# A change to a kernel

A Trainium2 kernel in raw Bass. Each change is traced through the code before it is run; then its result is given, and at the end why.

## The inputs

From the reference program:

~~~python
kernel_name = 'mk_recurrent_d2_jaxref_r8_273d60'
~~~

The reference program's inputs, by name, type and shape:

~~~text
L0_attn_x: float32 [2, 1024, 128]
L0_attn_w_qkv: float32 [128, 3072]
L0_attn_b_qkv: float32 [3072]
L0_attn_w_out: float32 [1024, 128]
L0_attn_b_out: float32 [128]
L0_ffn_router_w: float32 [128, 16]
L0_ffn_router_bias: float32 [16]
L0_ffn_expert_gate_w: float32 [15, 128, 64]
L0_ffn_expert_up_w: float32 [15, 128, 64]
L0_ffn_expert_down_w: float32 [15, 64, 128]
L0_ffn_conv_w: float32 [64, 128, 3]
L0_ffn_shared_up_w: float32 [128, 64]
L0_ffn_shared_down_w: float32 [64, 128]
L1_attn_gamma: float32 [128]
L1_attn_w_qkv: float32 [128, 3072]
L1_attn_w_out: float32 [1024, 128]
L1_ffn_w1_w: float32 [512, 128]
L1_ffn_w1_s: float32 [512]
L1_ffn_w2_w: float32 [512, 128]
L1_ffn_w2_s: float32 [512]
L1_ffn_h1_w: float32 [512, 512]
L1_ffn_h1_s: float32 [512]
L1_ffn_h2_w: float32 [512, 512]
L1_ffn_h2_s: float32 [512]
L1_ffn_w3_w: float32 [128, 512]
L1_ffn_w3_s: float32 [128]
~~~

## The kernel

This version passes the check below. Parts that the changes do not touch are left out, as marked.

~~~python
import math
from contextlib import ExitStack
import concourse.bass as bass
from concourse import mybir
F32 = mybir.dt.float32
F32R = mybir.dt.float32r
ACT = mybir.ActivationFunctionType
ALU = mybir.AluOpType
AX_X = mybir.AxisListType.X
P = 128
SEQS, LEN = 2, 1024
TOKENS = SEQS * LEN
CH = 512
CHUNKS = TOKENS // CH
# ... lines 15 to 19 left out
TT = CH // P
EXPERTS = 16
EPAIRS = EXPERTS // 2
HALO = 2
# ... lines 24 to 34 left out
KB = 1024
W_QK = 2 * P
W_V = W_QK + P
class Place:
    def __init__(self, nc, ctx, tag=""):
        self.nc, self.ctx, self.tag = nc, ctx, tag
    def sb(self, name, shape, dt=F32):
        return self.ctx.enter_context(self.nc.sbuf_tensor(self.tag + name, shape, dt))
    def ps(self, name, shape):
        return self.ctx.enter_context(self.nc.psum_tensor(self.tag + name, shape, F32))
    def sem(self, name):
        return self.ctx.enter_context(self.nc.semaphore(self.tag + name))
# ... lines 47 to 51 left out
        self.nc, self.at, self.tag = nc, -(-start // 32) * 32, tag
    def sb(self, name, shape, dt=F32):
        t = self.nc.alloc_sbuf_tensor_at(self.tag + name, shape, dt, offset=self.at)
        self.at += -(-4 * math.prod(shape[1:]) // 32) * 32
        return t
class Const:
    pass
def tile(t):
    return slice(t * P, t * P + P)
# ... lines 61 to 74 left out
def first_norm(nc, c, a, x, xn, eps, weights_t, moe_raw, moe_w, sel_raw, sel, w, room, at, banks,
# ... lines 76 to 80 left out
    rb = room.sb("rb", [P, TT, EXPERTS])
# ... lines 82 to 95 left out
    centred, squares = (room.sb(n, [P, SEQS, CH]) for n in ("cen", "sq"))
    norm, inverse = (room.sb(n, [P, 2, TT]) for n in ("norm", "inv"))
    less = room.sb("less", [P, P])
    s_x = [at.sem(f"s_x{i}") for i in range(CHUNKS)]
    s_ident, s_cols, s_wq, s_wo, s_mask, s_bq, s_bk, s_bv, s_pos, s_l, s_raw = (
        at.sem(n) for n in ("s_ident", "s_cols", "s_wq", "s_wo0", "s_mask0", "s_bq", "s_bk", "s_bv", "s_pos", "s_l", "s_raw"))
    s_wkv = [at.sem(f"s_wkv{i}") for i in range(2)]
    s_fill, s_mean, s_cen, s_sq, s_var, s_sd, s_rs, s_spread, s_cur, s_less = (
        at.sem(n + "0") for n in ("s_fill", "s_mean", "s_cen", "s_sq", "s_var", "s_sd", "s_rs", "s_spread", "s_cur", "s_less"))
    s_logits, s_lg, s_whi, s_parts, s_route, s_rex, s_turn, s_wt, s_pad = (
        at.sem(n) for n in ("s_logits", "s_lg", "s_whi0", "s_parts", "s_route", "s_rex", "s_turn", "s_wt", "s_pad"))
# ... lines 107 to 120 left out
    TILES = (slice(0, 1), slice(1, TT))
    bank = [banks[:, n, :] for n in (6, 7)]
# ... lines 123 to 127 left out
    def sync(sp):
# ... lines 129 to 149 left out
        sp.dma_start(rb[:, :, :], a["rb"].rearrange("p (t n) -> p t n", t=TT)).then_inc(s_l, 16)
# ... lines 151 to 159 left out
    def tensor_var(pe, p, to):
        pe.wait_ge(s_sq, p + 1)
        for t in range(TT):
            mm = pe.matmul(to[:, t:t + 1], squares[:, p % 2, tile(t)], c.mean[:, 0:1], start=True, stop=True)
        mm.then_inc(s_var, 1)
    def tensor_spread(pe, p, to):
        for t in range(TT):
            mm = pe.transpose(to[:, tile(t)], inverse[:, p % 2, t:t + 1].to_broadcast([P, P]), c.ident[:, :])
        mm.then_inc(s_spread, 1)
    def tensor_first_mean(pe, p):
        pe.wait_ge(s_x[p], 16)
        for seq in range(SEQS):
            mm = pe.matmul(piece(two_banks[p], p)[:, seq, :], c.mean[:, :], piece(firsts(x), p)[:, seq, :],
                           start=True, stop=True)
        mm.then_inc(s_mean, 1)
    def tensor_first_var(pe, p):
        pe.wait_ge(s_sq, p + 1)
        for seq in range(SEQS):
            for t in range(TT)[TILES[p]]:
                mm = pe.matmul(two_banks[p][:, seq, t:t + 1], squares[:, seq, tile(t)], c.mean[:, 0:1],
                               start=True, stop=True)
        mm.then_inc(s_var, 1)
    def tensor_first_spread(pe, p):
        pe.wait_ge(s_rs, p + 1)
        for seq in range(SEQS):
            for t in range(TT)[TILES[p]]:
                mm = pe.transpose(two_banks[p][:, seq, tile(t)], inverse[:, seq, t:t + 1].to_broadcast([P, P]),
                                  c.ident[:, :])
        mm.then_inc(s_spread, 1)
    def tensor_awake(pe, times):
        for _ in range(times):
            pe.matmul(banks[:, 0, 0:P], c.mean[:, :], c.mean[:, :], start=True, stop=True)
# ... lines 192 to 200 left out
    def tensor_logits(pe, of):
        for t in of:
            first = HALO + t % TT * P
            mm = pe.matmul(bank[0][:, t * EXPERTS:(t + 1) * EXPERTS], xn[:, t // TT, first:first + P], rw[:, :],
# ... lines 205 to 209 left out
    def tensor(pe, i):
# ... lines 211 to 221 left out
        elif i == VAR:
            for p in (2, 3):
                tensor_var(pe, p, bank[0][:, p % 2 * TT:p % 2 * TT + TT])
        elif i in SPREAD:
            pe.wait_ge(s_rs, 3)
# ... lines 227 to 231 left out
        else:
            pe.wait_ge(s_route, ROUTE["lo"])
            k = TURNED[i]
            for t in range(TT):
                mm = pe.transpose(bank[0][:, tile(t)], cm[:, k * TT + t, :], c.ident[:, :])
            mm.then_inc(s_turn, 1)
    def bank_free(pe, i):
# ... lines 239 to 241 left out
        elif i == VAR:
            pe.wait_ge(s_sd, 3)
        elif i in SPREAD:
# ... lines 245 to 247 left out
        elif i in TURNED:
            pe.wait_ge(s_wt, TURNED[i] + 1)
    def scalar_square(act, p):
        act.wait_ge(s_mean, p + 1)
        act.wait_ge(s_cur, 2)
        act.activation(squares[:, p % 2, :], bank[p % 2], ACT.Square).then_inc(s_sq, 1)
        act.activation(centred[:, p % 2, :], bank[p % 2], ACT.Copy).then_inc(s_cen, 1)
    def scalar_table(act):
        act.activation(c.idle[:, :], eps[:, :], ACT.Exp)
    def scalar_begin(act):
        load_queries(act, a, w, s_bq)
        act.wait_ge(s_fill, 1)
        act.activation(norm[:, 0, 0:1], eps[:, :], ACT.Sqrt)
        scalar_first_square(act, 0)
        scalar_first_root(act, 0)
    def scalar_first_square(act, p):
        act.wait_ge(s_cen, p + 1)
        act.activation(piece(squares, p), piece(centred, p), ACT.Square).then_inc(s_sq, 1)
    def scalar_first_root(act, p):
        act.wait_ge(s_var, p + 1)
        act.activation(norm[:, :, TILES[p]], two_banks[p][:, :, TILES[p]], ACT.Sqrt, bias=eps[:, :]).then_inc(s_sd, 1)
    def scalar(act, i):
# ... lines 270 to 272 left out
        elif i == VAR:
            act.wait_ge(s_var, CHUNKS)
            act.activation(norm[:, :, :].rearrange("r p t -> r (p t)"), bank[0][:, 0:2 * TT], ACT.Sqrt, bias=eps[:, :])\
               .then_inc(s_sd, 1)
# ... lines 277 to 279 left out
        elif i in TURNED:
# ... lines 281 to 283 left out
    def vector_norm(dve, p):
        dve.wait_ge(s_spread, p + 1)
        dve.wait_ge(s_cen, p + 1)
        dve.tensor_tensor(xn[:, ORDER[p], HALO:], centred[:, p % 2, :], bank[0], ALU.mult).then_inc(s_cur, 1)
    def vector_first_centre(dve, p):
        dve.wait_ge(s_mean, p + 1)
        dve.tensor_tensor(piece(centred, p), piece(firsts(x), p), piece(two_banks[p], p), ALU.subtract).then_inc(s_cen, 1)
# ... lines 291 to 294 left out
    def vector_inverse(dve, p):
        dve.wait_ge(s_sd, p + 1)
        dve.reciprocal(inverse[:, :, TILES[p]], norm[:, :, TILES[p]]).then_inc(s_rs, 1)
    def vector_first_norm(dve, p):
        dve.wait_ge(s_spread, p + 1)
        dve.tensor_tensor(piece(firsts(xn)[:, :, HALO:], p), piece(centred, p), piece(two_banks[p], p), ALU.mult)\
           .then_inc(s_cur, 1)
    def vector_end(dve, i):
        if i == VAR:
            dve.wait_ge(s_sd, 3)
            dve.reciprocal(inverse[:, :, :], norm[:, :, :]).then_inc(s_rs, 1)
        elif i in SPREAD:
            vector_norm(dve, SPREAD[i])
        elif i == LOGITS:
            dve.wait_ge(s_logits, 1)
            dve.tensor_tensor(lg[:, :, :], bank[0][:, 0:ALL * EXPERTS].rearrange("r (k t n) -> r k (t n)", k=CHUNKS, n=EXPERTS),
                              rb[:, :, :].rearrange("p t n -> p (t n)").unsqueeze(1).to_broadcast([P, CHUNKS, TT * EXPERTS]),
# ... lines 312 to 316 left out
    def vector(dve, i):
# ... lines 318 to 322 left out
        elif i == LOGITS + 2:
# ... lines 324 to 329 left out
            dve.tensor_tensor(pr[:, :, E], ex[:, :, :], wide(rsm), ALU.mult).then_inc(s_route, 1)
# ... lines 331 to 337 left out
        elif i == LOGITS + 6:
            dve.wait_ge(s_route, ROUTE["two_eps"])
            dve.reciprocal(rtwo[:, :], two_eps[:, :]).then_inc(s_route, 1)
            dve.scalar_tensor_tensor(out=wt[:, :, :], in0=rep[:, :, E], scalar=0.0, in1=pr[:, :, E], op0=ALU.is_lt,
                                     op1=ALU.mult).then_inc(s_route, 1)
            dve.wait_ge(s_route, ROUTE["wt"])
            dve.tensor_tensor(cw[:, :, :], wt[:, :, :], wide(rtwo), ALU.mult).then_inc(s_route, 1)
# ... lines 345 to 367 left out
    def gpsimd_begin(pool):
        pool.memset(c.mean[:, :], 1.0 / P)
        pool.memset(eps[:, :], LN_EPS).then_inc(s_fill, 1)
        pool.memset(c.ones[:, :], 1.0)
        pool.memset(xn[:, 0, 0:HALO], 0.0)
        pool.memset(xn[:, HALVES, 0:HALO], 0.0)
# ... lines 374 to 379 left out
        pool.tensor_tensor(less[:, :], c.ident[:, :], c.mean[:, :], ALU.subtract).then_inc(s_less, 1)
    def gpsimd(pool, i):
        if i == 0:
            pool.wait_ge(s_cur, 2)
            pool.tensor_copy(xn[:, 1:CHUNKS:HALVES, 0:HALO], xn[:, 0:CHUNKS:HALVES, CH:CH + HALO])
# ... lines 385 to 409 left out
def head_attention(nc, c, xn, w, f, room, at, banks, s_oc):
# ... lines 411 to 418 left out
    QU = HEADS // UNIT
    UNITS = 3 * QU
# ... lines 421 to 435 left out
    s_bvh = at.sem("s_bvh")
# ... lines 437 to 442 left out
    s_same = at.sem("s_same")
    s_pj, s_q, s_k, s_vo, s_kb = (at.sem(n) for n in ("s_pj", "s_q", "s_k", "s_vo", "s_kb"))
    s_wvhi, s_wvlo, s_xvhi, s_xvlo, s_vst = (at.sem(n) for n in ("s_wvhi", "s_wvlo", "s_xvhi", "s_xvlo", "s_vst"))
    s_vt = [at.sem(f"s_vt{i}") for i in range(2)]
    s_score, s_mul, s_red, s_wide, s_o = (at.sem(n) for n in ("s_score", "s_mul", "s_red", "s_wide", "s_o"))
    s_top, s_sub, s_ex, s_sum, s_rec, s_prob, s_pt, s_ptc, s_y, s_yc = (
        at.sem(n) for n in ("s_top", "s_sub", "s_ex", "s_sum", "s_rec", "s_prob", "s_pt", "s_ptc", "s_y", "s_yc"))
# ... lines 450 to 453 left out
    def tokens_of(b):
        at_token = HALO + b % TT * BLK
        return xn[:, b // TT:CHUNKS:HALVES, at_token:at_token + BLK]
# ... lines 457 to 462 left out
    def wait_tokens(engine, b):
        engine.wait_ge(f.s_cur, 1 if b == 0 else 2 if b < TT else CHUNKS)
    def wait_heads(engine):
        for sem in f.s_wkv:
            engine.wait_ge(sem, 16)
# ... lines 468 to 471 left out
    FIRST, EACH = 2 * QU, UNITS // 2
    def units(i, of):
        all_units = [divmod(FIRST + i * EACH + u, UNITS) for u in of]
        return [(b, u) for b, u in all_units if b < BLOCKS]
    def tensor_project(pe, b, u):
        n = b * UNITS + u
        if u == 0 and b in (0, 1, TT):
# ... lines 479 to 569 left out
    def tensor_begin(pe):
        for u in range(FIRST):
# ... lines 572 to 620 left out
    def vector_same(dve, i, half):
# ... lines 622 to 624 left out
        dve.tensor_tensor(sm[half][:, :, :, :], scores, own_token.to_broadcast([P, SEQS, GROUPS // 2, HD]), ALU.mult)\
# ... lines 626 to 639 left out
    def vector_begin(dve):
        for u in range(FIRST):
# ... lines 642 to 676 left out
    def vector_last(dve):
# ... lines 678 to 687 left out
        dve.tensor_tensor(over_rows(prob[n % 2]), ex[n % 2][:, :, :, :], over_heads(rtotal[n % 2]), ALU.mult)\
# ... lines 689 to 730 left out
    def scalar_exp(act, n):
        act.wait_ge(s_sub, n + 1)
        act.activation(ex[n % 2][:, :, :, :], ex[n % 2][:, :, :, :], ACT.Exp, scale=SCALE).then_inc(s_ex, 1)
# ... lines 734 to 771 left out
    def gpsimd_wide(pool, n, r):
# ... lines 773 to 775 left out
        for seq in range(SEQS):
            t = pt[:, seq, r, :, :].rearrange("r h t -> r t h")
            d = pool.tensor_tensor(wide[r][:, seq, :, :, :],
                                   t.unsqueeze(3).to_broadcast([P, G // 2, HEADS, GROUPS]),
                                   own[:, :].unsqueeze(1).unsqueeze(1).to_broadcast([P, G // 2, HEADS, GROUPS]), ALU.mult)
# ... lines 781 to 803 left out
        pool.wait_ge(f.s_bk, 16 * 2 * SEQS)
        for j in range(QU):
            gpsimd_keys(pool, 0, j)
        gpsimd_tokens(pool, 0)
        pool.wait_ge(s_wvhi, 1)
        pool.tensor_tensor(w.wkv_lo[:, :, HD:P], w.wkv[:, :, HD:P], w.wv_hi[:, :, :].bitcast(F32), ALU.subtract).then_inc(s_wvlo, 1)
        pool.wait_ge(s_same, 1)
    def gpsimd(pool, i):
        n = i - 1
        if i >= 2:
            gpsimd_wide(pool, i - 2, 0)
        if 0 <= n:
            pool.wait_ge(s_top, n + 1)
            pool.tensor_tensor(ex[n % 2][:, :, :, :], sc[n % 2][:, :, :, :], over_heads(top[n % 2]), ALU.subtract)\
                .then_inc(s_sub, 1)
        if i >= 2:
            gpsimd_wide(pool, i - 2, 1)
        if 0 <= n:
            if n >= 2:
                pool.wait_ge(s_pt, n - 1)
            pool.wait_ge(s_rec, n + 1)
            pool.tensor_tensor(over_rows(prob[n % 2]), ex[n % 2][:, :, :, :], over_heads(rtotal[n % 2]), ALU.mult)\
                .then_inc(s_prob, 1)
        if i % 2 and i // 2 + 1 < BLOCKS:
            gpsimd_tokens(pool, i // 2 + 1)
        if i % 2 == 0 and i // 2 + 1 < BLOCKS:
            for j in range(QU):
                gpsimd_keys(pool, i // 2 + 1, j)
        f.gpsimd(pool, i)
    s.sync, s.scalar_begin = sync, scalar_begin
    s.tensor_begin, s.tensor, s.tensor_scores = tensor_begin, tensor, tensor_scores
    s.vector_begin, s.vector, s.vector_last = vector_begin, vector, vector_last
    s.scalar = scalar
    s.gpsimd_begin, s.gpsimd = gpsimd_begin, gpsimd
    s.tensor_outs, s.tensor_turn, s.tensor_y, s.gpsimd_wide = tensor_outs, tensor_turn, tensor_y, gpsimd_wide
    s.scalar_exp, s.scalar_out, s.scalar_turned, s.scalar_y = scalar_exp, scalar_out, scalar_turned, scalar_y
    s.s_mul, s.s_ptc, s.s_oc, s.s_yc = s_mul, s_ptc, s_oc, s_yc
    return s
def experts(nc, c, f, head, x, xn, xr, xr_hi, xr_lo, eps, weights_t, moe_w, sel, at, only, keep):
    s = Const()
    banks = at.banks(*((n, [P, CH]) for n in ("g_ps0", "u_ps0", "g_ps1", "u_ps1", "w_ps0", "w_ps1", "y_ps", "n_ps")))
    g_ps, u_ps, w_ps = ([banks[i][:, :] for i in of] for of in ((0, 2), (1, 3), (4, 5)))
    y_ps, n_ps = (t[:, :] for t in banks[6:])
    x_hi, x_lo = ([only.sb(f"xm_{part}{i}", [P, HALO + CH], F32R) for i in range(2)] for part in ("hi", "lo"))
    sg, su = ([only.sb(f"{n}{i}", [P, CH]) for i in range(2)] for n in ("sg", "su"))
    RING = 4
    h = [only.sb(f"h{i}", [P, CH]) for i in range(RING)]
# ... lines 851 to 873 stand in the diff
            return 0, ()
        return n // EPAIRS - 1, NORMS[slice(*NORMS_AT[n % EPAIRS])] if n % EPAIRS else ()
    def parts(n):
        return n // EPAIRS - 2 if n % EPAIRS == 0 and n >= 2 * EPAIRS else None
    def gates(kn):
        return (n_ps, n_ps) if kn < LAST else (gate[:, :], new[:, :])
    def means(kn):
        return n_ps if kn < CHUNKS - 1 else y_ps
    def scalar_root_table(act):
        act.activation(idle[:, :], eps[:, :], ACT.Sqrt)
    def hi_lo(w, e):
        return [t[:, tile(e)] for t in moe_w[w]]
    now = slice(HALO, HALO + CH)
    def tensor_norm(pe, kn, name):
        if name == "mean":
            pe.wait_ge(s_new, kn + 1)
            pe.matmul(means(kn), c.mean[:, :], x[:, kn, :], start=True, stop=True).then_inc(s_mean, 1)
        elif name == "var":
            pe.wait_ge(s_sq, kn + 1)
            for t in range(TT):
                mm = pe.matmul(n_ps[:, t:t + 1], squares[:, tile(t)], c.mean[:, 0:1], start=True, stop=True)
            mm.then_inc(s_var, 1)
        elif name == "spread":
            pe.wait_ge(s_rs, kn + 1)
            for t in range(TT):
# ... lines 899 to 911 stand in the diff
            mm.then_inc(s_rspread, 1)
    def scalar_norm(act, kn, name):
        if name == "gate":
            if kn == 0:
                act.wait_ge(head.s_yc, head.TURNS)
            elif kn < LAST:
                act.wait_ge(s_xr, kn)
            if kn == LAST:
                act.wait_ge(s_y, ALL)
            else:
                act.wait_ge(s_sum, kn + 1)
            act.activation(gates(kn)[0], y_ps if kn == LAST else res[:, :], ACT.Silu).then_inc(s_gate, 1)
        elif name == "sq":
            act.wait_ge(s_cen, kn + 1)
            act.activation(squares[:, :], centred[:, :], ACT.Square).then_inc(s_sq, 1)
# ... lines 927 to 938 stand in the diff
    def vector_norm(dve, kn, name):
        if name == "sum":
            dve.wait_ge(s_y, (kn + 1) * EPAIRS)
            dve.wait_ge(s_own, kn + 1)
            dve.tensor_tensor(res[:, :], own[:, :], y_ps, ALU.add).then_inc(s_sum, 1)
        elif name == "gated":
            dve.wait_ge(s_gate, kn + 1)
            dve.scalar_tensor_tensor(out=gates(kn)[1], in0=c.y[:, kn * CH:kn * CH + CH], scalar=c.cols[:, 0:1],
                                     in1=gates(kn)[0], op0=ALU.add, op1=ALU.mult).then_inc(s_gated, 1)
        elif name == "new":
            dve.wait_ge(s_gated, kn + 1)
            dve.tensor_tensor(x[:, kn, :], x[:, kn, :], gates(kn)[1], ALU.add).then_inc(s_new, 1)
        elif name == "cen":
            dve.wait_ge(s_mean, kn + 1)
            dve.tensor_tensor(centred[:, :], x[:, kn, :], means(kn), ALU.subtract).then_inc(s_cen, 1)
        elif name == "rs":
            dve.wait_ge(s_sd, kn + 1)
            dve.reciprocal(inverse[:, :], norm[:, :]).then_inc(s_rs, 1)
# ... lines 957 to 964 stand in the diff
            dve.reciprocal(rinverse[:, :], rclip[:, :]).then_inc(s_rrs, 1)
        elif name == "xr":
            dve.wait_ge(s_gcol, 1)
            dve.wait_ge(s_rspread, kn + 1)
            dve.scalar_tensor_tensor(out=xr[:, kn, :], in0=xn[:, kn, now], scalar=gcol[:, :], in1=n_ps,
                                     op0=ALU.mult, op1=ALU.mult).then_inc(s_xr, 1)
        elif name == "xr_lo":
            dve.wait_ge(s_xrhi, kn + 1)
            dve.tensor_tensor(xr_lo[:, kn, :], xr[:, kn, :], xr_hi[:, kn, :].bitcast(F32), ALU.subtract)\
               .then_inc(s_xrlo, 1)
    def tensor_gates(pe, n):
        def product(to, w, e, k, cut, first, last):
            hi, lo = hi_lo(w, e)
            pe.matmul(to, hi, x_hi[k % 2][:, cut], start=first, stop=False)
            pe.matmul(to, lo, x_hi[k % 2][:, cut], start=False, stop=False)
            return pe.matmul(to, hi, x_lo[k % 2][:, cut], start=False, stop=last)
        k, e = n // EPAIRS, n % EPAIRS
        if e == 0:
            pe.wait_ge(s_xlo, k + 1)
        if n == 0:
            pe.wait_ge(f.s_parts, f.PARTS)
        if n == 1:
            pe.wait_ge(head.s_mul, 2 * head.TURNS)
        if n >= 2:
            pe.wait_ge(s_sg, n - 1)
        mm = product(g_ps[n % 2], "wg", e, k, now, True, e < EPAIRS - 1)
        if e == EPAIRS - 1:
            product(g_ps[n % 2], "wc", 0, k, slice(0, CH), False, False)
            mm = product(g_ps[n % 2], "wc", 1, k, slice(1, 1 + CH), False, True)
        mm.then_inc(s_g, 1)
        if n >= 2:
            pe.wait_ge(s_su, n - 1)
        product(u_ps[n % 2], "wu", e, k, now, True, True).then_inc(s_u, 1)
    def tensor_weights(pe, n):
        k, e = n // EPAIRS, n % EPAIRS
        if e == 0 and k:
            pe.wait_ge(s_own, k)
        if n == 1:
            pe.wait_ge(head.s_ptc, head.TURNS)
        if n >= 2:
            pe.wait_ge(s_h, n - 1)
        pe.matmul(w_ps[n % 2], sel[:, tile(e)], weights_t[:, k, :], start=True, stop=True).then_inc(s_w, 1)
    def tensor(pe, n):
        k, e = n // EPAIRS, n % EPAIRS
        after_y = e == 0 and k
        if n < ALL:
            tensor_gates(pe, n)
# ... lines 1012 to 1015 left out
            tensor_weights(pe, n)
        kn, names = norms(n)
        for name in names:
            tensor_norm(pe, kn, name)
        if n < ALL and e == EPAIRS - 1:
            pe.wait_ge(s_h, n)
            pe.matmul(w_ps[0], sel[:, EPAIRS * P:], weights_t[:, k, :], start=True, stop=True).then_inc(s_w8, 1)
    def tensor_down(pe, n):
        t = n - 2
        if 0 <= t < ALL:
            k_y, e_y = t // EPAIRS, t % EPAIRS
            if t == 0:
                pe.wait_ge(head.s_oc, 2 * head.TURNS - 1)
            if e_y == 0 and k_y:
                pe.wait_ge(s_sum, k_y)
            if t == ALL - 1:
                pe.wait_ge(s_own, CHUNKS)
                pe.matmul(y_ps, c.ident[:, :], own[:, :], start=False, stop=False)
            pe.wait_ge(s_hlo, t + 1)
            hi, lo = hi_lo("wd", e_y)
            r = t % RING
            pe.matmul(y_ps, hi, h_hi[r][:, :], start=e_y == 0, stop=False)
            pe.matmul(y_ps, lo, h_hi[r][:, :], start=False, stop=False)
            pe.matmul(y_ps, hi, h_lo[r][:, :], start=False, stop=e_y == EPAIRS - 1).then_inc(s_y, 1)
    def scalar_x(act):
        act.activation(x_hi[0][:, :], xn[:, 0, :], ACT.Copy).then_inc(s_xhi, 1)
    def scalar(act, n):
        k, e = n // EPAIRS, n % EPAIRS
        if n < ALL:
            if n >= 2:
                act.wait_ge(s_su, n - 1)
            act.wait_ge(s_g, n + 1)
            act.activation(sg[n % 2][:, :], g_ps[n % 2], ACT.Silu).then_inc(s_sg, 1)
        kn, names = norms(n)
        for name in names:
            if name in FIRST:
                scalar_norm(act, kn, name)
        t = n - 1
        if 0 <= t < ALL:
            r = t % RING
            if t >= RING:
                act.wait_ge(s_y, t - RING + 1)
            act.wait_ge(s_h, t + 1)
            act.activation(h_hi[r][:, :], h[r][:, :], ACT.Copy).then_inc(s_hhi, 1)
        if e == 3 and k + 1 < CHUNKS:
            if k >= 1:
                act.wait_ge(s_u, k * EPAIRS)
            act.activation(x_hi[(k + 1) % 2][:, :], xn[:, k + 1, :], ACT.Copy).then_inc(s_xhi, 1)
# ... lines 1064 to 1070 stand in the diff
    def vector_x(dve):
        dve.wait_ge(s_xhi, 1)
        dve.tensor_tensor(x_lo[0][:, :], xn[:, 0, :], x_hi[0][:, :].bitcast(F32), ALU.subtract).then_inc(s_xlo, 1)
    def vector(dve, n):
        k, e = n // EPAIRS, n % EPAIRS
        if n == 0:
            dve.wait_ge(f.s_cols, 16)
            dve.tensor_scalar(gcol[:, :], c.cols[:, 1:2], 1.0, float(P) ** 0.5, ALU.add, ALU.mult).then_inc(s_gcol, 1)
        dve.wait_ge(s_u, n + 1)
        dve.wait_ge(s_sg, n + 1)
        dve.tensor_tensor(su[n % 2][:, :], sg[n % 2][:, :], u_ps[n % 2], ALU.mult).then_inc(s_su, 1)
        if n >= RING:
            dve.wait_ge(s_hlo, n - RING + 1)
        dve.wait_ge(s_w, n + 1)
        dve.wait_ge(s_su, n + 1)
        dve.tensor_tensor(h[n % RING][:, :], su[n % 2][:, :], w_ps[n % 2], ALU.mult).then_inc(s_h, 1)
        if e == EPAIRS - 1:
            if k:
                dve.wait_ge(s_sum, k)
            dve.wait_ge(s_w8, k + 1)
            dve.tensor_tensor(own[:, :], xn[:, k, now], w_ps[0], ALU.mult).then_inc(s_own, 1)
        kn, names = norms(n)
        for name in names:
            vector_norm(dve, kn, name)
        if parts(n) is not None:
            vector_norm(dve, parts(n), "xr_lo")
    def gpsimd_xr_lo(pool, kn):
        pool.wait_ge(s_xrlo, kn)
        pool.wait_ge(s_xrhi, kn + 1)
        pool.tensor_tensor(xr_lo[:, kn, :], xr[:, kn, :], xr_hi[:, kn, :].bitcast(F32), ALU.subtract).then_inc(s_xrlo, 1)
    def gpsimd(pool, n):
        k, e = n // EPAIRS, n % EPAIRS
        t = n - 1
        if 0 <= t < ALL:
            r = t % RING
            if t >= RING:
                pool.wait_ge(s_y, t - RING + 1)
            pool.wait_ge(s_hhi, t + 1)
            pool.tensor_tensor(h_lo[r][:, :], h[r][:, :], h_hi[r][:, :].bitcast(F32), ALU.subtract).then_inc(s_hlo, 1)
        if e == 3 and k + 1 < CHUNKS:
            pool.wait_ge(s_xhi, k + 2)
            pool.tensor_tensor(x_lo[(k + 1) % 2][:, :], xn[:, k + 1, :], x_hi[(k + 1) % 2][:, :].bitcast(F32),
                               ALU.subtract).then_inc(s_xlo, 1)
    s.ALL, s.res = ALL, res
    s.tensor, s.scalar, s.vector, s.gpsimd = tensor, scalar, vector, gpsimd
    s.tensor_gates, s.tensor_weights, s.tensor_down = tensor_gates, tensor_weights, tensor_down
    s.scalar_x, s.vector_x = scalar_x, vector_x
    s.tensor_norm, s.scalar_norm, s.vector_norm = tensor_norm, scalar_norm, vector_norm
# ... lines 1119 to 1121 left out
    s.s_gate, s.s_cen, s.s_sd, s.s_xn, s.s_rsd, s.s_xr, s.s_xrlo = s_gate, s_cen, s_sd, s_xn, s_rsd, s_xr, s_xrlo
    return s
def second_attention(nc, c, head, e, a, xr, xr_hi, xr_lo, early, pairs, late, at):
    s = Const()
    BLOCK = P // TT
    w_raw = early.sb("w_raw", [P, PAIRS, W_V])
    wo = early.sb("wo", [P, PAIRS, P])
    q_max = early.sb("q_max", [P, LEN], F32R)
    minus = early.sb("minus", [P, P], F32R)
    mx_part = early.sb("mx_part", [P, 2, KT, 2])
    mx_row, mx_turned = early.sb("mx_row", [P, BLOCK], F32R), early.sb("mx_turned", [P, BLOCK])
    w_hi, w_lo = (pairs.sb(n, [P, PAIRS, W_QK], F32R) for n in ("w_hi", "w_lo"))
    q_raw = e.res[:, :]
    TWO = 2 * P
    q_hi, q_lo, k_hi, d_hi = ([place.sb(n, [P, size], F32R) for place in (pairs, late)]
                              for n, size in (("q_hi", LEN), ("q_lo", LEN), ("k_hi", LEN), ("d_hi", LEN - TWO)))
    d_all, d_lo = [], []
    for place in (pairs, late):
        d_all.append(Region(nc, place.at).sb("d_all", [P, LEN]))
        d_lo.append(place.sb("d_lo", [P, LEN], F32R))
    k_all = early.sb("k_all", [P, LEN - TWO])
    v_cur = late.sb("v_cur", [P, 2, KT, P])
    RING = 6
    prob = late.sb("prob", [P, RING, 2, CH])
    acc = late.sb("acc", [P, HALVES, 2, CH])
    o_sum, rden, o_n = (late.sb(n, [P, HALVES, CH]) for n in ("o_sum", "rden", "o_n"))
    st_ps, mx_ps, o_ps, pj_ps = at.banks(("st_ps", [P, 2, 2, CH]), ("mx_ps", [P, 2, CH]), ("o_ps", [P, CH]),
                                         ("pj_ps", [P, CH]))
    s_fill, s_rowfill, s_w, s_wo, s_whi, s_wlo = (
        at.sem(n) for n in ("s_fill", "s_rowfill", "s_w1", "s_wo", "s_whi1", "s_wlo"))
    s_pj, s_first = at.sem("s_pj"), at.sem("s_first")
    s_st, s_exp, s_acc, s_pv = (at.sem(n) for n in ("s_st", "s_exp", "s_acc", "s_pv"))
    s_mx, s_mxr, s_row, s_turned, s_max = (at.sem(n) for n in ("s_mx", "s_mxr", "s_row", "s_turned1", "s_max"))
    s_v, s_den, s_osum, s_rcp, s_on, s_out = (
        at.sem(n) for n in ("s_v", "s_den", "s_osum", "s_rcp", "s_on", "s_out"))
    s_qhi, s_lo, s_khi, s_kall, s_d = (at.sem(n) for n in ("s_qhi", "s_lo", "s_khi", "s_kall", "s_d"))
    s_qraw = at.sem("s_qraw")
    s_dhi, s_dlo = (at.sem(n) for n in ("s_dhi", "s_dlo"))
    BATCHES = 8
    ADDS = 14
    RCPS = 4
    INVERT = {6: (0, 0, 0), 7: (0, 1, 0), 0: (0, 2, -1), 1: (0, 3, -1),
              2: (1, 0, -1), 3: (1, 1, -1), 4: (1, 2, -1), 5: (1, 3, -1)}
    QK = (("qk", 1, 0), ("qk", 0, 0), ("qk", 0, 1), ("qk", 1, 1))
    SLOT_CUT = 12
    BEFORE = (QK[0], QK[1], QK[2], QK[3], None, ("v", 0), None, ("v", 1))
    AFTER = {1: ("den", 1), 3: ("out", 0), 5: ("den", 0), 7: ("out", 1)}
    AHEAD = {**{u: 1 for u in QK}, ("v", 0): 1, ("v", 1): 1, ("den", 0): 0,
# ... lines 1170 to 1177 stand in the diff
    def before(m, b):
        if BEFORE[b] is None:
            return None
        q = m + AHEAD[BEFORE[b]]
        return (q, BEFORE[b]) if 0 <= q < STEPS else None
    def after(m, b):
        if b not in AFTER:
            return None
        q = m + AHEAD[AFTER[b]]
        return (q, AFTER[b]) if 0 <= q < STEPS else None
    def maximum(m, b, second):
        n = 2 * (BATCHES * m + b + 5) + second - 1
        return (n // 16, n % 16) if 0 <= n < 16 * STEPS else None
    def maxima_there(m, b):
        if not three(m, b):
            return None
        q, n = maximum(m, b, 1)
        return q, ("max", n)
# ... lines 1196 to 1202 stand in the diff
        return divmod((16 * q + n + 1) // 2 - 5, BATCHES)
    def second_there(q, n):
        return n % 2 == 0 and three(*batch_of(q, n))
    def apart(q, n):
        return three(*batch_of(q, n))
    first_out, all_out, count = {}, {}, 0
    for q in range(STEPS):
        for n in range(16):
            first_out[q, n] = count + 1
            count += 2 if apart(q, n) else 1
            all_out[q, n] = count
    MXR_END = count
    def aside(q, u):
        if u not in BEFORE:
            return False
        b = BEFORE.index(u)
        return three(q - AHEAD[u], b)
    turns = [(0, QK[3]), (0, ("v", 0)), (0, ("v", 1)), (0, QK[2])]
    turns += [u for m in range(STEPS + 1) for b in range(BATCHES)
              for u in [before(m, b), after(m, b)] + norm_at(m, b) if u]
    pj_uses = turns[:4]
    pj_uses += [u for m in range(STEPS + 1) for b in range(BATCHES)
                for u in [maxima_there(m, b), unit_there(m, b), after(m, b)] + norm_at(m, b) if u and u[1] != ("norm", "mean")]
    turn_of = {turn: n for n, turn in enumerate(pj_uses)}
    count_of = {turn: n + 1 for n, turn in enumerate([t for t in turns if t[1][0] != "norm"])}
    def half_of(half):
        return slice(half * CH, half * CH + CH)
    def rows(h):
        return slice(HD * h, HD * h + HD)
    def chunk(q, half):
        return q // PAIRS * HALVES + half
    def sync(sp):
        sp.wait_ge(head.s_yc, head.TURNS)
        for p in range(PAIRS):
            sp.dma_start(w_raw[:, p, :], a["w1"][p, :, :]).then_inc(s_w, 16)
        for p in range(PAIRS):
            sp.dma_start(wo[:, p, :], a["wo1"][p, :, :]).then_inc(s_wo, 16)
    def sync_max(sp, q, half):
        sp.wait_ge(s_turned, 2 * q + half + 1)
        if q:
            sp.wait_ge(s_st, 16 * (q - 1) + KT * half + 2)
        else:
            sp.wait_ge(s_fill, 1)
        heads = q_max[0:P:HD, half_of(half)].bitcast(F32).rearrange("h (i n) -> h i n", i=TT)
        for block in range(TT):
            of = slice(block * BLOCK, block * BLOCK + BLOCK)
            sp.dma_start(heads[:, :, of], mx_turned[of.start:of.start + 2 * TT, :]).then_inc(s_max, 16)
    def bank_free(pe, turn):
        if turn == 0:
            pe.wait_ge(e.s_xr, LAST)
            return
        unit_out(pe, *pj_uses[turn - 1])
    def unit_out(pe, q, u):
        if u[0] == "max":
            pe.wait_ge(s_mxr, all_out[q, u[1]])
        elif u[0] == "qk":
            _, t, half = u
            if t and q == 0:
                pe.wait_ge(s_kall, half + 1)
            else:
                pe.wait_ge(s_d if t else s_lo, 2 * q + half + 1)
        elif u[0] == "v":
            pe.wait_ge(s_v, 2 * q + u[1] + 1)
        elif u[0] == "den":
            pe.wait_ge(s_den, 2 * q + u[1] + 1)
# ... lines 1268 to 1278 stand in the diff
        p = q % PAIRS
        to = unit_bank(q, u)
        if (q, u) == (0, QK[0]):
            pe.wait_ge(e.s_sg, e.ALL - 1)
        elif (q, u) == (0, QK[1]):
            pe.wait_ge(e.s_su, e.ALL - 1)
        elif aside(q, u):
            pe.wait_ge(s_mxr, all_out[maximum(q - AHEAD[u], BEFORE.index(u), 0)])
        else:
            bank_free(pe, turn_of[q, u])
        if u[0] == "qk":
            _, t, half = u
            if u == QK[0] and q < PAIRS:
                pe.wait_ge(s_wlo, q + 1)
            if u == QK[0] and q % PAIRS == 0:
                pe.wait_ge(e.s_xrlo, chunk(q, 1) + 1)
            hi, lo = xr_hi[:, chunk(q, half), :], xr_lo[:, chunk(q, half), :]
            pe.matmul(to, w_hi[:, p, tile(t)], hi, start=True, stop=False)
            pe.matmul(to, w_hi[:, p, tile(t)], lo, start=False, stop=False)
            mm = pe.matmul(to, w_lo[:, p, tile(t)], hi, start=False, stop=True)
        elif u[0] == "v":
            for i in range(TT):
                for h in range(2):
                    mm = pe.matmul(to[rows(h), tile(i)], xr[:, chunk(q, u[1]), i * P + h * HD:i * P + h * HD + HD],
                                   w_raw[:, p, W_QK:W_V], start=True, stop=True, skip_group_check=True)
        elif u[0] == "den":
            half = u[1]
            pe.wait_ge(s_acc, ADDS * q + 7 * (half + 1))
            for h in range(2):
                mm = pe.matmul(pj_ps[rows(h), :], c.ones[:, 0:HD], acc[:, half, h, :],
                               start=True, stop=True, skip_group_check=True)
        else:
            half = u[1]
            if q == 0 and half == 0:
                pe.wait_ge(s_wo, 16 * PAIRS)
            pe.wait_ge(s_on, 2 * q + half + 1)
            for h in range(2):
                mm = pe.matmul(pj_ps[rows(h), :], wo[:, p, rows(h)], o_n[:, half, :], start=True, stop=True,
                               skip_group_check=True)
        mm.then_inc(s_first if q == 0 and u in QK[:2] else s_pj, 1)
    def maxima_banks(q, n):
        if q == 0 and early_bank(n) is not None:
            return [st_ps[:, early_bank(n), h, :] for h in range(2)]
        if second_there(q, n):
            return [mx_ps[:, 0, :], pj_ps[:, :]]
        return [mx_ps[:, h, :] for h in range(2)]
    def early_bank(n):
# ... lines 1326 to 1355 left out
    def tensor_scores(pe, m, slot):
# ... lines 1357 to 1377 left out
        if fresh:
            if j == 0:
                pe.wait_ge(s_max, 16 * TT * (2 * m + half + 1))
# ... lines 1381 to 1398 left out
    def tensor_awake(pe, times):
        pe.wait_ge(e.s_gate, CHUNKS)
        for _ in range(times):
            pe.matmul(o_ps[:, :], w_hi[:, 0, tile(0)], xr_hi[:, 0, :], start=True, stop=True)
# ... lines 1403 to 1423 left out
    def tensor(pe, m, b):
# ... lines 1425 to 1445 left out
        for q, u in norm_at(m, b):
            if u[1] != "mean":
                bank_free(pe, turn_of[q, u])
            e.tensor_norm(pe, LAST, u[1])
# ... lines 1450 to 1456 left out
    def scalar_unit(act, q, u):
# ... lines 1458 to 1475 left out
        elif u[0] == "v":
# ... lines 1477 to 1479 left out
            act.activation(v_cur[:, q % 2, TT * u[1]:TT * u[1] + TT, :],
                           unit_bank(q, u).rearrange("p (t n) -> p t n", t=TT), ACT.Copy).then_inc(s_v, 1)
# ... lines 1482 to 1495 left out
    def scalar_begin(act):
# ... lines 1497 to 1504 left out
        e.scalar_norm(act, LAST, "gate")
        scalar_unit(act, 0, ("v", 1))
        scalar_unit(act, 0, QK[2])
    def scalar(act, m, b):
        if m < STEPS:
            for slot in (2 * b, 2 * b + 1):
# ... lines 1511 to 1516 left out
                act.activation(prob[:, n % RING, :, :], st_ps[:, slot % 2, :, :], ACT.Exp, scale=SCALE).then_inc(s_exp, 1)
        names = NORMS_AT.get((m, b), ())
        for name in names:
            if name not in ROOTS:
                e.scalar_norm(act, LAST, name)
# ... lines 1522 to 1525 left out
        roots = [name for name in names if name in ROOTS]
# ... lines 1527 to 1534 left out
        for name in roots:
            e.scalar_norm(act, LAST, name)
# ... lines 1537 to 1567 left out
    def vector_maxima(dve, q, n):
# ... lines 1569 to 1576 left out
        if n in (7, 15):
            first = 0 if n == 7 else TT
            dve.wait_ge(s_mxr, all_out[q, n])
            dve.reduce_max(mx_row[:, 0:2 * TT].rearrange("p (h i) -> p h i", h=2), mx_part[:, :, first:first + TT, :], AX_X)\
# ... lines 1581 to 1583 left out
            if turned:
                dve.wait_ge(s_max, 16 * TT * turned)
# ... lines 1586 to 1595 left out
    def vector_normalize(dve, q, half):
# ... lines 1597 to 1600 left out
        dve.tensor_tensor(o_n[:, half, :], o_sum[:, half, :], rden[:, half, :], ALU.mult).then_inc(s_on, 1)
    def vector_begin(dve):
# ... lines 1603 to 1612 left out
        e.vector_norm(dve, LAST, "gated")
        e.vector_norm(dve, LAST, "new")
        vector_maxima(dve, 0, 10)
    def vector(dve, m, b):
# ... lines 1617 to 1622 left out
        for name in NORMS_AT.get((m, b), ()):
            e.vector_norm(dve, LAST, name)
# ... lines 1625 to 1652 left out
    def gpsimd(pool, m, slot):
# ... lines 1654 to 1656 left out
        if (m, slot) == XR_LO_AT:
            e.gpsimd_xr_lo(pool, LAST)
        if j == 0:
            return
        new, total = prob[:, (16 * m + slot) % RING, :, :], acc[:, half, :, :]
# ... lines 1662 to 1669 left out
        pool.tensor_tensor(total, old, new, ALU.add).then_inc(s_acc, 1)
# ... lines 1671 to 1681 left out
def last_network(nc, c, e, t2, a, x, xn, out, raw, at, token_places, weight_place, pair_place, raw_place, late_place):
# ... lines 1683 to 1689 left out
    RING = 3
# ... lines 1691 to 1695 left out
    gate, res, fin = (late_place.sb(n, [P, CH]) for n in ("gate_m", "res_m", "fin"))
    idle = c.idle
    BANKS = 7
    bank = at.banks(*((f"bank{i}", [P, CH]) for i in range(BANKS + 1)))
    s_raw, s_hi_w, s_lo_w, s_lo_v = at.sem("s_raw2"), at.sem("s_hi_w"), at.sem("s_lo_w"), at.sem("s_lo_v")
    s_full = [at.sem(f"s_full{i}") for i in range(BANKS)]
    s_sg, s_t, s_a, s_hi, s_hi_a, s_lo = (at.sem(n) for n in ("s_sgm", "s_t", "s_a", "s_him", "s_hi_a", "s_lom"))
    s_xhi, s_xlo, s_last, s_gate, s_mul, s_fin, s_store = (
        at.sem(n) for n in ("s_xhim", "s_xlom", "s_last", "s_gatem", "s_mul", "s_fin", "s_store"))
# ... lines 1705 to 1709 left out
    def use(k, layer, m, second=0):
# ... lines 1711 to 1721 left out
    def sync_raw(sp):
        sp.wait_ge(e.s_xrlo, CHUNKS)
# ... lines 1724 to 1777 left out
    part_no = {(k, i): sum(len(p) for p in PARTS[:k]) + i + 1 for k in range(CHUNKS) for i in range(len(PARTS[k]))}
# ... lines 1779 to 1821 left out
    def scalar_first(act, k, m):
# ... lines 1823 to 1826 left out
        act.activation(sg[m % 2][:, :], bank[b][:, :], ACT.Silu, scale=col(0, m)).then_inc(s_sg, 1)
# ... lines 1828 to 1831 left out
    def scalar_hidden(act, k, layer, m):
# ... lines 1833 to 1836 left out
        act.activation(whole[w_no % RING][:, :], bank[b][:, :], ACT.Gelu, scale=col(1 + layer, m)).then_inc(s_a, 1)
    def scalar_last(act, k):
        for i, of in enumerate(PARTS[k]):
# ... lines 1840 to 1842 left out
            act.activation(gate[:, of], last_bank(i)[:, of], ACT.Silu, scale=col(4, 0)).then_inc(s_gate, 1)
    def vector_x(dve, k):
# ... lines 1845 to 1850 left out
        dve.tensor_copy(x_hi[:, :], xn[:, k, HALO:]).then_inc(s_xhi, 1)
        dve.wait_ge(s_xhi, k + 1)
        dve.tensor_tensor(x_lo[:, :], xn[:, k, HALO:], x_hi[:, :].bitcast(F32), ALU.subtract).then_inc(s_xlo, 1)
# ... lines 1854 to 1857 left out
    def vector_first(dve, k, m):
# ... lines 1859 to 1866 left out
        dve.scalar_tensor_tensor(out=whole[w_no % RING][:, :], in0=bank[b][:, :], scalar=col(1, m), in1=sg[m % 2][:, :],
                                 op0=ALU.mult, op1=ALU.mult).then_inc(s_t, 1)
# ... lines 1869 to 1889 left out
    def vector_last(dve, k):
        for i, of in enumerate(PARTS[k]):
            tokens = slice(k * CH + of.start, k * CH + of.stop)
            dve.wait_ge(s_gate, part_no[k, i])
            dve.tensor_tensor(res[:, of], c.y[:, tokens], gate[:, of], ALU.mult).then_inc(s_mul, 1)
# ... lines 1895 to 1906 left out
def two_layers(nc, a, out):
    with ExitStack() as ctx:
        at = Place(nc, ctx)
        c = Const()
        c.ident = at.sb("ident", [P, P])
        c.ones = at.sb("ones", [P, P])
        c.mean = at.sb("mean", [P, P])
# ... lines 1914 to 1916 left out
        xn = at.sb("xn", [P, CHUNKS, HALO + CH])
# ... lines 1918 to 1920 left out
        xr = at.sb("xr", [P, CHUNKS, CH])
        xr_hi, xr_lo = (at.sb(n, [P, CHUNKS, CH], F32R) for n in ("xr_hi", "xr_lo"))
# ... lines 1923 to 1930 left out
        FIRST = nc.sbuf_base
        room = Region(nc, FIRST)
# ... lines 1933 to 1941 left out
        HEAD = room.at
        room = Region(nc, HEAD, "ha_")
        banks, = at.banks(("ha_banks", [P, 8, CH]))
        s_oc = at.sem("ha_s_oc")
        first = first_norm(nc, c, a, x, xn, eps, weights_t, moe_raw, moe_w, sel_raw, sel, w, room, at,
                           banks, s_oc)
        head = head_attention(nc, c, xn, w, first, room, Place(nc, ctx, "ha_"), banks, s_oc)
        w.wo, w.bq, w.bk, w.pos, w.mask_h, w.mask_g = (room.sb("head_" + n, [P, *size]) for n, size in HEAD_W.items())
        only = Region(nc, HEAD)
        keep = Region(nc, HEAD + 41 * KB)
        pairs = Region(nc, HEAD + 56 * KB)
        early = Region(nc, HEAD + 91 * KB)
        late = Region(nc, FIRST)
        e = experts(nc, c, first, head, x, xn, xr, xr_hi, xr_lo, eps, weights_t, moe_w, sel, at, only, keep)
        t2 = second_attention(nc, c, head, e, a, xr, xr_hi, xr_lo, early, pairs, late, at)
# ... lines 1957 to 1960 left out
        end = last_network(nc, c, e, t2, a, x, xn, out, raw, at, token_places, Region(nc, WEIGHTS), Region(nc, HEAD + 56 * KB),
                           Region(nc, HEAD + 91 * KB), Region(nc, FIRST))
# ... lines 1963 to 2156 left out
def kernel(**inputs):
# ... lines 2158 to 2180 left out
    a["rb"] = np.tile(i["L0_ffn_router_bias"], (P, TT))
    conv = i["L0_ffn_conv_w"]
    for n, name, shared in (("wg", "gate", conv[:, :, HALO].T), ("wu", "up", i["L0_ffn_shared_up_w"])):
# ... lines 2184 to 2225 left out
~~~

## The check

Each version is built for the chip and then run in the instruction-level simulator with its race detector on. The run must end, and the outputs must be finite and agree with the reference within bounds. A version can fail by a data race, a semaphore race, a deadlock, NaN or inf, wrong values, a read of memory that it has not written, or a refusal by the build. The simulator fills memory that was never written with NaN and refuses most reads of bytes that still belong to an earlier tile. The race detector takes semaphore waits and drains, with what follows from them, as order. Queue order serves between TensorE's matmuls and transposes, except in the row-tile case below; on another engine it does not order a compute instruction's write after an earlier compute instruction's read, whatever the distance. It also counts as data races, when nothing orders them, two engines on one PSUM bank and 32-partition quadrant, reads included; two matmuls from different row tiles of one tiling mode into one bank and quadrant; and two Pool instructions in which different Q7 cores both read or both write the same 16 partitions, the cores being counted from each operand's start partition. A wait on an engine's compute instruction covers its earlier compute instructions. Most reads of SBUF or PSUM bytes last written under another tensor's name are refused, padding included.

## Change 1, to the kernel above

~~~diff
--- before.py
+++ after.py
@@ -851,23 +851,24 @@
     h_hi, h_lo = ([only.sb(f"h{i}{part}", [P, CH], F32R) for i in range(RING)] for part in ("hi", "lo"))
     gcol, idle = keep.sb("gcol", [P, 1]), c.idle
     own, gate, res, new = (keep.sb(n, [P, CH]) for n in ("own", "gate", "res", "new"))
-    centred, squares, rsquares = (keep.sb(n, [P, CH]) for n in ("n1cen", "n1sq", "r1sq"))
-    norm, inverse, rnorm, rclip, rinverse = (keep.sb(n, [P, TT]) for n in ("n1norm", "n1inv", "r1norm", "r1clip", "r1inv"))
+    centred, squares = (keep.sb(n, [P, CH]) for n in ("n1cen", "n1sq"))
+    norm, inverse, root, rnorm, rclip, rinverse = (
+        keep.sb(n, [P, TT]) for n in ("n1norm", "n1inv", "n1root", "r1norm", "r1clip", "r1inv"))
     s_g, s_u, s_w, s_sg, s_su, s_h, s_hhi, s_hlo, s_y = (
         at.sem(n) for n in ("s_g", "s_u", "s_w", "s_sg", "s_su", "s_h", "s_hhi", "s_hlo", "s_y"))
     s_xhi, s_xlo, s_w8, s_own, s_sum, s_gate, s_gated, s_new = (
         at.sem(n) for n in ("s_xhi", "s_xlo", "s_w8", "s_own", "s_sum", "s_gate", "s_gated", "s_new"))
     s_mean, s_cen, s_sq, s_var, s_sd, s_rs, s_spread, s_xn = (
         at.sem(n) for n in ("s_mean", "s_cen", "s_sq", "s_var", "s_sd", "s_rs", "s_spread", "s_xn"))
-    s_rsq, s_rvar, s_rsd, s_rclip, s_rrs, s_rspread, s_xr, s_xrhi, s_xrlo = (
-        at.sem(n) for n in ("s_rsq", "s_rvar", "s_rsd", "s_rclip", "s_rrs", "s_rspread", "s_xr", "s_xrhi", "s_xrlo"))
+    s_rsd, s_rnorm, s_rclip, s_rrs, s_rspread, s_xr, s_xrhi, s_xrlo = (
+        at.sem(n) for n in ("s_rsd", "s_rnorm", "s_rclip", "s_rrs", "s_rspread", "s_xr", "s_xrhi", "s_xrlo"))
     s_gcol = at.sem("s_gcol")
     ALL = CHUNKS * EPAIRS
     LAST = CHUNKS - 1
-    NORMS = ("sum", "gate", "gated", "new", "mean", "cen", "sq", "var", "sd", "rs", "spread", "xn",
-             "rsq", "rvar", "rsd", "rclip", "rrs", "rspread", "xr", "xr_hi", "xr_lo")
-    NORMS_AT = ((), (0, 1), (1, 4), (4, 6), (6, 10), (10, 12), (12, 17), (17, 19))
-    FIRST = ("sq", "rsq")
+    NORMS = ("sum", "gate", "gated", "new", "mean", "cen", "sq", "var", "sd", "rsd", "rs", "rnorm", "rclip", "rrs",
+             "spread", "xn", "rspread", "xr", "xr_hi", "xr_lo")
+    NORMS_AT = ((), (0, 1), (1, 4), (4, 6), (6, 13), (13, 15), (15, 16), (16, 17))
+    FIRST = ("sq",)
     ROOTS = ("sd", "rsd")
     def norms(n):
         if n < EPAIRS or n >= ALL:
@@ -899,13 +900,9 @@
                 mm = pe.matmul(n_ps[:, tile(t)], inverse[:, t:t + 1].to_broadcast([P, P]), c.ident[:, :],
                                start=True, stop=True)
             mm.then_inc(s_spread, 1)
-        elif name == "rvar":
-            pe.wait_ge(s_rsq, kn + 1)
-            for t in range(TT):
-                mm = pe.matmul(n_ps[:, t:t + 1], rsquares[:, tile(t)], c.ones[:, 0:1], start=True, stop=True)
-            mm.then_inc(s_rvar, 1)
         elif name == "rspread":
             pe.wait_ge(s_rrs, kn + 1)
+            pe.wait_ge(s_xn, kn + 1)
             for t in range(TT):
                 mm = pe.matmul(n_ps[:, tile(t)], rinverse[:, t:t + 1].to_broadcast([P, P]), c.ident[:, :],
                                start=True, stop=True)
@@ -927,12 +924,8 @@
         elif name == "sd":
             act.wait_ge(s_var, kn + 1)
             act.activation(norm[:, :], n_ps[:, 0:TT], ACT.Sqrt, bias=eps[:, :]).then_inc(s_sd, 1)
-        elif name == "rsq":
-            act.wait_ge(s_xn, kn + 1)
-            act.activation(rsquares[:, :], xn[:, kn, now], ACT.Square).then_inc(s_rsq, 1)
         elif name == "rsd":
-            act.wait_ge(s_rvar, kn + 1)
-            act.activation(rnorm[:, :], n_ps[:, 0:TT], ACT.Sqrt).then_inc(s_rsd, 1)
+            act.activation(root[:, :], n_ps[:, 0:TT], ACT.Sqrt, scale=float(P)).then_inc(s_rsd, 1)
         elif name == "xr_hi":
             act.wait_ge(s_xr, kn + 1)
             act.activation(xr_hi[:, kn, :], xr[:, kn, :], ACT.Copy).then_inc(s_xrhi, 1)
@@ -957,8 +950,12 @@
         elif name == "xn":
             dve.wait_ge(s_spread, kn + 1)
             dve.tensor_tensor(xn[:, kn, now], centred[:, :], n_ps, ALU.mult).then_inc(s_xn, 1)
+        elif name == "rnorm":
+            dve.wait_ge(s_rsd, kn + 1)
+            dve.wait_ge(s_rs, kn + 1)
+            dve.tensor_tensor(rnorm[:, :], root[:, :], inverse[:, :], ALU.mult).then_inc(s_rnorm, 1)
         elif name == "rclip":
-            dve.wait_ge(s_rsd, kn + 1)
+            dve.wait_ge(s_rnorm, kn + 1)
             dve.tensor_scalar(rclip[:, :], rnorm[:, :], RMS_EPS, None, ALU.max).then_inc(s_rclip, 1)
         elif name == "rrs":
             dve.wait_ge(s_rclip, kn + 1)
@@ -1064,7 +1061,7 @@
         if parts(n) is not None:
             scalar_norm(act, parts(n), "xr_hi")
         for name in names:
-            if name in ROOTS:
+            if name == "sd":
                 scalar_root_table(act)
             if name not in FIRST:
                 scalar_norm(act, kn, name)
@@ -1170,8 +1167,8 @@
              ("den", 1): -1, ("out", 0): -1, ("out", 1): -1}
     MX = [(i, keys) for first in (0, TT) for keys in range(2) for i in range(first, first + TT)]
     LAST = CHUNKS - 1
-    NORMS_AT = {(0, 0): ("mean",), (0, 1): ("cen", "sq"), (0, 2): ("var", "sd"), (0, 3): ("rs", "spread"),
-                (0, 4): ("xn", "rsq", "rvar", "rsd"), (0, 6): ("rclip", "rrs"), (0, 7): ("rspread",),
+    NORMS_AT = {(0, 0): ("mean",), (0, 1): ("cen", "sq"), (0, 2): ("var", "sd", "rsd"),
+                (0, 3): ("rs", "rnorm", "rclip", "rrs", "spread"), (0, 4): ("xn",), (0, 7): ("rspread",),
                 (1, 0): ("xr",), (1, 1): ("xr_hi",)}
     XR_LO_AT = 2, KT
     ROOTS = ("sd", "rsd")
@@ -1196,7 +1193,7 @@
     def unit_there(m, b):
         return None if three(m, b) else before(m, b)
     def norm_at(m, b):
-        return [(LAST, ("norm", n)) for n in NORMS_AT.get((m, b), ()) if n in ("mean", "var", "spread", "rvar", "rspread")]
+        return [(LAST, ("norm", n)) for n in NORMS_AT.get((m, b), ()) if n in ("mean", "var", "spread", "rspread")]
     def three(m, b):
         return m >= 1 and b % (BATCHES // 2) != 0 and BATCHES * m + b < BATCHES * (STEPS - 1) + 3
     def batch_of(q, n):
@@ -1268,11 +1265,9 @@
         elif u[0] == "out":
             pe.wait_ge(s_out, 2 * q + u[1] + 1)
         elif u[1] == "var":
-            pe.wait_ge(e.s_sd, CHUNKS)
+            pe.wait_ge(e.s_rsd, CHUNKS)
         elif u[1] == "spread":
             pe.wait_ge(e.s_xn, CHUNKS)
-        elif u[1] == "rvar":
-            pe.wait_ge(e.s_rsd, CHUNKS)
         else:
             pe.wait_ge(e.s_xr, CHUNKS)
     def tensor_unit(pe, q, u):
~~~

### Trace

1. The diff, hunk by hunk.
 - Buffers: `rsquares` goes and `root` ([P, TT], 16 bytes used) arrives in `keep`. `s_rsq` and `s_rvar` go, `s_rnorm` arrives. `NORMS`, `NORMS_AT` and `FIRST` are rewritten.
 - `tensor_norm`: the "rvar" matmuls go, and "rspread" gains `pe.wait_ge(s_xn, kn + 1)`.
 - `scalar_norm`: "rsq" goes. "rsd" loses its `s_rvar` wait and reads `n_ps[:, 0:TT]` with scale 128 into `root`.
 - `vector_norm`: "rnorm" is new, and "rclip" waits on `s_rnorm`.
 - `scalar`: the root table is primed only before "sd".
 - `second_attention`: its `NORMS_AT`, `norm_at` and `unit_out` follow, with "var" now freed by `s_rsd`.

2. Is the arithmetic right? "sd" gives sqrt(var+eps) and "rs" its reciprocal. The old path took the root of the sum of xn² over 128 channels. With xn = centred·inverse that sum is 128·var·inverse², whose root is sqrt(128·var)·inverse, so `root * inverse` matches up to rounding. `root` is written by "rsd" and read by "rnorm" after `dve.wait_ge(s_rsd, kn + 1)`. `inverse` has `dve.wait_ge(s_rs, kn + 1)`. The values are as intended.

3. Space and operands. `keep` loses one [P, 512] fp32 buffer (2048 bytes) and gains a padded 32 bytes, so it shrinks. `rnorm` has two SBUF inputs on VectorE, [P, TT] each, all starting at partition 0. The "rsd" activation reads PSUM in fp32 and writes SBUF, which ScalarE may do. No build objection appears here.

4. The slices, counted by hand. Indices: sum 0, gate 1, gated 2, new 3, mean 4, cen 5, sq 6, var 7, sd 8, rsd 9, rs 10, rnorm 11, rclip 12, rrs 13, spread 14, xn 15, rspread 16, xr 17, xr_hi 18, xr_lo 19.
 - e=1: (0,1) sum.
 - e=2: (1,4) gate, gated, new.
 - e=3: (4,6) mean, cen.
 - e=4: (6,13) sq to rclip.
 - e=5: (13,15) rrs, spread.
 - e=6: (15,16) xn.
 - e=7: (16,17) rspread only.
 The old last slice (17,19) held rspread and xr. In the new one "xr" at index 17 is in no slice.

5. Is "xr" issued elsewhere for kn = 0, 1, 2? `vector` calls `vector_norm` for `names`, and for `parts(n)` with "xr_lo" alone. The attention phase uses `LAST` = 3 through its own table, at (1, 0). So `s_xr` gets no increment in the experts loop.
 At n=16, `parts(16)` = 16//8 − 2 = 0, and ScalarE meets "xr_hi" with `act.wait_ge(s_xr, kn + 1)`, that is `s_xr >= 1`. The value is 0. The only "xr" in view lies in the attention phase, behind the ScalarE gates and `bank_free`, which itself asks `pe.wait_ge(e.s_xr, LAST)` = 3. ScalarE therefore stops at n=16 for good. This is a hang, unless an earlier fault ends the run.

6. What happens before n=16? The first norm is kn=0, from n=9. At n=12 TensorE runs "var" into `n_ps[:, 0:4]`. ScalarE then runs "sd" (`s_sd` = 1) and "rsd" (`s_rsd` = 1), both reading `n_ps`. VectorE runs "rs" after `dve.wait_ge(s_sd, kn + 1)`, taking `s_rs` to 1, and only afterwards "rnorm", which waits on `s_rsd`.

7. Does the next write of `n_ps` wait for "rsd"? At n=13 TensorE runs "spread": `pe.wait_ge(s_rs, kn + 1)`, i.e. `s_rs >= 1`, then four matmuls over `n_ps[:, 0:512]`. The chain behind `s_rs` = 1 is "rs", then "sd", then "var". "rsd" comes after "sd" on ScalarE and "rnorm" after "rs" on VectorE, so neither is in that chain.
 Formerly "sd" was the only reader between "var" and "spread", and `s_rs` covered it. The added read has no such cover.

8. Can other TensorE waits before the n=13 spread supply the order?
 - `tensor_gates(13)` waits for `s_sg >= 12` and `s_su >= 12`. The ScalarE Silu for pair 11 was issued at n=11, before "rsd" at n=12. Even the pair 12 Silu precedes it, and the first Silu after it is pair 13.
 - `tensor_weights(13)` waits for `s_h >= 12`, tied to pair 11.
 - `tensor_down` at n=13 would have t=11 and wait for `s_hlo >= 12`. Its source `s_hhi` 12 is issued by ScalarE at n=12, ahead of the `names` loop that holds "sd" and "rsd".
 - The earlier VectorE work behind `s_rs` waits on `s_sg >= 13` (pair 12), also before "rsd".
 None of the printed waits covers "rsd". Lines 1012 to 1015 are left out, so they are not counted for or against.

9. Result for that pair: ScalarE reads `n_ps[:, 0:4]` while TensorE may write the same bank and the same bytes. The Trainium skill's PSUM page says a TensorE write and a ScalarE read in one bank and quadrant collide and are not arbitrated. The detector counts this as a data race by missing order, so it does not depend on the length of the window.

10. Does the attention phase have the same gap? There "var" is freed by `pe.wait_ge(e.s_rsd, CHUNKS)` when the next use of `pj_uses` comes, so kn=3 is guarded. The experts loop has no counterpart.

11. Remaining waits. "rspread" writes `n_ps` after "xn" read it, and `pe.wait_ge(s_xn, kn + 1)` orders that; it is needed because `rrs` now finishes before "xn". `rclip` and `rinverse` follow `s_rnorm` and `s_rclip`. `centred` is still read by "xn" before the next "cen" can come. For the table, "rsd" follows "sd" directly, both Sqrt, so one priming is enough.

12. Weighing. Two faults stand. The dropped "xr" hangs ScalarE at n=16 on `s_xr >= 1`. The unordered "rsd" read against the "spread" write is met at n=12 and n=13 for kn=0, before the hang, and is missing from the wait graph on every schedule. The data race on the `n_ps` bank is forecast first. The hang is the alternative if the run reports a stuck wait before any race.

Verdict before the run: it fails with a data race (chance of passing: 3 in 100).

### Result

The version failed with a data race.

~~~text
PsumBankConflict: PSUM bank conflict (core 0): PE WRITE(n_ps) and the earlier Activation READ(n_ps) both use PSUM bank 7, partitions 0-31, and nothing orders them: the earlier instruction is Activation instruction #283 and engine PE is only synchronized with Activation instructions through #282.
Prior Instruction I-9115 : ACT Activation out=[dt.float32@n1root_156_set:[[4, 128], [1, 4]]] in=[dt.float32@n_ps_set:[[512, 128], [1, 4]], 0, 128, 0] func=ActivationFunctionType.Sqrt  update:S[s_rsd]++1
Current Instruction I-2979 :  PE Matmult wait:S[s_rs]>=1 out=[dt.float32@n_ps_set:[[512, 128], [1, 128]]] in=[dt.float32@ident_set:[[128, 128], [1, 128]], dt.float32@n1inv_155_set:[[4, 128], [0, 128]]] start_tensor_calc=True stop_tensor_calc=True tile_size=(128, 128) tile_position=(0, 0) 
~~~

## Trying a fix

Step 7 found it: Activation #283 is "rsd", and `S[s_rs]>=1` on "spread" covers only #282, "sd". A direct `s_rsd` wait there orders the read. Step 5's dropped "xr" would hang next, so the last slice must again reach index 17.

~~~diff
--- before.py
+++ after.py
@@ -868,5 +868,5 @@
     NORMS = ("sum", "gate", "gated", "new", "mean", "cen", "sq", "var", "sd", "rsd", "rs", "rnorm", "rclip", "rrs",
              "spread", "xn", "rspread", "xr", "xr_hi", "xr_lo")
-    NORMS_AT = ((), (0, 1), (1, 4), (4, 6), (6, 13), (13, 15), (15, 16), (16, 17))
+    NORMS_AT = ((), (0, 1), (1, 4), (4, 6), (6, 13), (13, 15), (15, 16), (16, 18))
     FIRST = ("sq",)
     ROOTS = ("sd", "rsd")
@@ -897,4 +897,5 @@
         elif name == "spread":
             pe.wait_ge(s_rs, kn + 1)
+            pe.wait_ge(s_rsd, kn + 1)
             for t in range(TT):
                 mm = pe.matmul(n_ps[:, tile(t)], inverse[:, t:t + 1].to_broadcast([P, P]), c.ident[:, :],
~~~

ScalarE issues "rsd" at n=12 without needing the spread of n=13, so the new wait closes no cycle. With "xr" at e=7, `s_xr` reaches 3 before the attention phase and its bank waits. For kn=3 the `s_rsd` wait repeats what `bank_free` ensures. The remaining risk lies in left-out attention lines around the roots and in the buffers that moved within `keep`. Chance of passing: 88 in 100.

The patched version passed the check.

The pass confirms that the two hunks together remove the race and let the run end; no run tested either hunk alone, so the hang is not proven, and the patched version was not run on a chip. The patch cures the fault. It gives up only the overlap of "spread" with "rsd", which was the race itself, and keeps the change whole.

## Why change 1 failed

The deciding rule is the check's: two engines on one PSUM bank and quadrant must be ordered, reads included. Before the change "sd" was the last read ahead of "spread", so `s_rs` was enough, and the old "rsd" was covered through "rclip" and `s_rrs` before "rspread". The Trainium skill's PSUM page says the hardware does not arbitrate: an overlap raises `PSUM_COLLISION` and can return wrong read data. A chip would be harmed whenever the two overlap; how often is not run.

The trace in hindsight. The forecast was right. Steps 7 and 8 decided it, and both hold. Step 8 set aside the left-out lines between the gates and `tensor_weights`; the message settles that nothing there gives the order. The hang of steps 4 and 5 was never seen in a run, since the race ended the first run before n=16. The patched version does not have it: its last slice (16, 18) holds "rspread" and "xr".

To carry over. When a second reader of a PSUM bank is added after an existing one, check that the waits ahead of another engine's next access to that bank and quadrant cover the new reader too, directly, through a chain of waits, or through a wait on a later compute instruction of the reader's engine. When a name list is reindexed, recount every slice for dropped names.
